# A change to a kernel

A Trainium2 kernel in Tile for eight cores. Each change is traced through the code before it is run; then its result is given, and at the end why.

## The inputs

From the reference program:

~~~python
kernel_name = 'mk_adaln_d1_jaxref_r4_396dff'
~~~

The reference program's inputs, by name, type and shape, before any split over the cores:

~~~text
L0_attn_x: bfloat16 [4, 1024, 256]
L0_attn_Wq: bfloat16 [256, 256]
L0_attn_bq: bfloat16 [256]
L0_attn_Wk: bfloat16 [256, 256]
L0_attn_bk: bfloat16 [256]
L0_attn_Wv: bfloat16 [256, 256]
L0_attn_bv: bfloat16 [256]
L0_attn_Wo: bfloat16 [256, 256]
L0_attn_bo: bfloat16 [256]
L0_ffn_wf: bfloat16 [256, 256]
L0_ffn_uf: bfloat16 [256, 256]
L0_ffn_bf: bfloat16 [256]
L0_ffn_wi: bfloat16 [256, 256]
L0_ffn_ui: bfloat16 [256, 256]
L0_ffn_bi: bfloat16 [256]
L0_ffn_wc: bfloat16 [256, 256]
L0_ffn_uc: bfloat16 [256, 256]
L0_ffn_bc: bfloat16 [256]
L0_ffn_wo: bfloat16 [256, 256]
L0_ffn_uo: bfloat16 [256, 256]
L0_ffn_bo: bfloat16 [256]
L0_ffn_in_c: bfloat16 [256]
L0_c: bfloat16 [4, 256]
L0_wmod: bfloat16 [256, 1536]
~~~

## The kernel

This version passes the check below.

~~~python
from concourse import mybir
import concourse.bass as bass
from concourse.masks import make_identity
F32 = mybir.dt.float32
BF = mybir.dt.bfloat16
ACT = mybir.ActivationFunctionType
ALU = mybir.AluOpType
AX = mybir.AxisListType
ET = mybir.EngineType
GROUPS = [list(range(8))]
EPS = 1e-5
SHIFT = 1.7 / 12.8
R_MIN, R_MAX = 1e-30, 1e28
ENGS = {ET.PE, ET.Activation, ET.DVE, ET.SP, ET.Pool}
def input_shard_spec():
    ab = ("core_a", "core_b")
    return {
        "L0_attn_x": (ab, None, None),
        "L0_c": (ab, None),
        "L0_attn_Wq": ("hbm", None),
        "L0_attn_Wk": ("hbm", None),
        "L0_attn_Wv": ("hbm", None),
        "L0_attn_bq": ("hbm",),
        "L0_attn_bv": ("hbm",),
    }
def flat(ap):
    n = len(ap.shape)
    names = " ".join("abcdef"[: n - 1])
    return ap.rearrange(f"p {names} -> p ({names})")
def kernel(tc, ins, outs):
    nc = tc.nc
    with (
        tc.sbuf_pool(name="const", bufs=1) as cp,
        tc.sbuf_pool(name="stage", bufs=2) as stp,
        tc.sbuf_pool(name="probs", bufs=4) as pp,
        tc.sbuf_pool(name="ph2", bufs=2) as p2,
        tc.psum_pool(name="psS", bufs=2) as psS,
        tc.psum_pool(name="psA", bufs=2) as psA,
        tc.psum_pool(name="psW", bufs=2) as psW,
    ):
        with tc.manual_schedule(engines=ENGS):
            miss, repeat = body(tc, nc, ins, outs[0], cp, stp, pp, p2, psS, psA, psW)
        redo = nc.values_load(miss[0:1, 0:1], min_val=0, max_val=1)
        with tc.If(redo > 0):
            repeat()
def body(tc, nc, ins, out, cp, stp, pp, p2, psS, psA, psW):
    x_d = ins["L0_attn_x"]
    row = lambda nm: ins[nm].rearrange("(o f) -> o f", o=1)
    xt = cp.tile([128, 8, 256], BF, name="xt")
    c_row = cp.tile([1, 256], BF, name="c_row")
    wmod = cp.tile([128, 2, 1536], BF, name="wmod")
    wmod_d = ins["L0_wmod"].rearrange("(k p) f -> p k f", p=128)
    wraw = {nm: cp.tile([128, 256], BF, name=f"{nm}_raw") for nm in ("Wk", "Wq", "Wv")}
    bq_row = cp.tile([1, 2, 4, 32], BF, name="bq_row")
    bvp = cp.tile([128, 128], BF, name="bvp")
    nc.vector.memset(bq_row[:], 0.0)
    def load_x(t, n):
        nc.sync.dma_start(out=xt[:, t : t + n, :], in_=x_d[0, 128 * t : 128 * (t + n), :].rearrange("(t p) f -> p t f", p=128))
    load_x(0, 2)
    nc.scalar.dma_start(out=c_row[:], in_=ins["L0_c"][:, :])
    load_x(2, 2)
    nc.scalar.dma_start(out=wmod[:, :, 0:512], in_=wmod_d[:, :, 0:512])
    nc.sync.dma_start(out=wraw["Wk"][:], in_=ins["L0_attn_Wk"][:, :])
    nc.sync.dma_start(out=wraw["Wq"][:], in_=ins["L0_attn_Wq"][:, :])
    nc.sync.dma_start(out=wraw["Wv"][:], in_=ins["L0_attn_Wv"][:, :])
    nc.sync.dma_start(
        out=bq_row[:, :, :, 0:16],
        in_=ins["L0_attn_bq"].rearrange("(o g j i) -> o g j i", o=1, g=2, j=4),
    )
    load_x(4, 4)
    nc.sync.dma_start(out=bvp[:], in_=row("L0_attn_bv").broadcast_to([128, 128]))
    xs2 = cp.tile([64, 2, 8, 256], BF, name="xs2")
    nc.sync.dma_start(out=xs2[:], in_=x_d[0, :, :].rearrange("(i s p) f -> p i s f", i=2, s=8))
    nc.sync.dma_start(out=wmod[:, :, 512:1536], in_=wmod_d[:, :, 512:1536])
    wo_a = cp.tile([128, 2, 256], BF, name="wo_a")
    nc.sync.dma_start(out=wo_a[:], in_=ins["L0_attn_Wo"].rearrange("(c p) f -> p c f", p=128))
    boB = cp.tile([4, 256], BF, name="boB")
    nc.sync.dma_start(out=boB[:], in_=row("L0_attn_bo").broadcast_to([4, 256]))
    wf_raw = {}
    for nm in ("wi", "wc", "wf", "wo", "ui", "uc", "uf", "uo"):
        w = cp.tile([128, 2, 256], BF, name=f"{nm}_raw")
        nc.sync.dma_start(out=w[:], in_=ins["L0_ffn_" + nm].rearrange("(c p) f -> p c f", p=128))
        wf_raw[nm] = w
    frow = cp.tile([128, 4, 256], BF, name="frow")
    inc_row = cp.tile([1, 256], BF, name="inc_row")
    ident = cp.tile([128, 128], BF, name="ident")
    make_identity(nc, ident[:])
    mhalf = cp.tile([128, 8], F32, name="mhalf")
    nc.gpsimd.memset(mhalf[:], -0.5)
    ones = cp.tile([128, 128], BF, name="ones")
    nc.vector.memset(ones[:], 1.0)
    wz = cp.tile([128, 512], BF, name="wz")
    nc.vector.memset(wz[:], 0.0)
    selmask = cp.tile([128, 128], BF, name="selmask")
    nc.vector.memset(selmask[:], 0.0)
    kmask = cp.tile([128, 2], F32, name="kmask")
    nc.vector.memset(kmask[:], 0.0)
    for j in range(4):
        nc.vector.memset(selmask[32 * j : 32 * j + 16, 32 * j + 16 : 32 * j + 17], -SHIFT)
        nc.vector.memset(kmask[32 * j : 32 * j + 32, j % 2 : j % 2 + 1], 1.0)
    wT = {nm: cp.tile([128, 2, 2, 4, 32], BF, name=f"{nm}T") for nm in ("Wk", "Wq")}
    nc.vector.memset(wT["Wk"][:], 0.0)
    nc.vector.memset(wT["Wq"][:], 0.0)
    attZ = [cp.tile([128, 1088], BF, name=f"attZ{i}") for i in range(2)]
    for a in attZ:
        nc.vector.memset(a[:], 0.0)
    nc.vector.memset(frow[:], 0.0)
    gpad = cp.tile([128, 2, 256], BF, name="gpad")
    boga = cp.tile([128, 256], BF, name="boga")
    nc.vector.memset(gpad[:], 0.0)
    nc.vector.memset(boga[:], 0.0)
    th = cp.tile([1, 256], F32, name="th")
    nc.scalar.activation(th[:], c_row[:], ACT.Tanh, scale=0.5)
    sil = cp.tile([1, 256], BF, name="sil")
    hc = cp.tile([1, 256], F32, name="hc")
    nc.scalar.activation(hc[:], c_row[:], ACT.Copy, scale=0.5)
    nc.vector.scalar_tensor_tensor(sil[:], th[:], 1.0, hc[:], op0=ALU.add, op1=ALU.mult)
    krow = cp.tile([128, 1], F32, name="krow")
    xn = cp.tile([128, 8, 256], BF, name="xn")
    hT = [cp.tile([128, 1024], BF, name=f"hT{d}") for d in range(2)]
    st = cp.tile([128, 8, 6], F32, name="st")
    mv = cp.tile([128, 8, 2], F32, name="mv")
    rs = cp.tile([128, 8], F32, name="rs")
    modA = cp.tile([128, 4], F32, name="modA")
    def ln_stats(p):
        for t in (2 * p, 2 * p + 1):
            nc.vector.bn_stats(st[:, t, :], xt[:, t, :])
        for t in (2 * p, 2 * p + 1):
            nc.vector.bn_aggr(mv[:, t, :], st[:, t, :])
        r = rs[:, 2 * p : 2 * p + 2]
        nc.vector.tensor_scalar(r, mv[:, 2 * p : 2 * p + 2, 1], EPS, None, op0=ALU.add)
        nc.gpsimd.tensor_tensor(r, r, mhalf[:, 0:2], op=ALU.pow)
    def ln_apply(p, eng=nc.vector):
        for t in (2 * p, 2 * p + 1):
            eng.tensor_scalar(xn[:, t, :], xt[:, t, :], mv[:, t, 0:1], rs[:, t : t + 1], op0=ALU.subtract, op1=ALU.mult)
    def h_transpose(p, pool, tag, act=False):
        if act:
            pts = [pool.tile([128, 2, 128], BF, name=tag)[:] for _ in range(2)]
        else:
            one = pool.tile([128, 2, 2, 128], BF, name=tag)
            pts = [one[:, 0], one[:, 1]]
        for d in range(2):
            for t in range(2):
                nc.tensor.transpose(pts[d][:, t, :], xn[:, 2 * p + t, 128 * d : 128 * d + 128], ident[:])
        for d in range(2):
            pt = pts[d]
            dst = hT[d][:, 256 * p : 256 * p + 256]
            if act and d == 0:
                nc.scalar.activation(dst, flat(pt), ACT.Identity, scale=modA[:, 2 + d : 3 + d], bias=modA[:, d : d + 1])
            else:
                nc.vector.tensor_scalar(dst, flat(pt), modA[:, 2 + d : 3 + d], modA[:, d : d + 1], op0=ALU.mult, op1=ALU.add)
    def warm(n):
        ps = psS.tile([128, 2, 512], F32, name="S")
        for _ in range(n):
            nc.tensor.matmul(ps[:, 0, :], lhsT=ones[:], rhs=wz[:], start=True, stop=True)
    warm(7)
    ps = psA.tile([128, 512], F32, name="acc")
    for k in range(2):
        nc.tensor.matmul(ps[:, k : k + 1], lhsT=sil[0:1, 128 * k : 128 * k + 128], rhs=ones[0:1, 0:1], start=True, stop=True)
    scT = cp.tile([128, 2], BF, name="scT")
    nc.scalar.activation(scT[:], ps[:, 0:2], ACT.Copy)
    warm(2)
    ln_stats(0)
    ln_stats(1)
    nc.vector.reduce_sum(krow[:], ident[:, 16:128:32], axis=AX.X)
    ln_apply(0)
    ln_apply(1)
    ps = psA.tile([128, 512], F32, name="acc")
    for m in range(4):
        for k in range(2):
            nc.tensor.matmul(ps[:, m : m + 1], lhsT=wmod[:, k, 128 * m : 128 * m + 128], rhs=scT[:, k : k + 1], start=(k == 0), stop=(k == 1))
    nc.scalar.activation(modA[:, 0:2], ps[:, 0:2], ACT.Copy)
    nc.scalar.activation(modA[:, 2:4], ps[:, 2:4], ACT.Copy, bias=1.0)
    awk = cp.tile([128, 2, 2, 4, 32], BF, name="awk")
    def turn_w(nm):
        pt = psW.tile([128, 2, 128], BF, name="w")
        for d in range(2):
            nc.tensor.transpose(pt[:, d, :], wraw[nm][:, 128 * d : 128 * d + 128], ident[:])
        src = pt[:].rearrange("p d (g j i) -> p g d j i", g=2, j=4)
        for d in range(2):
            nc.scalar.activation(wT[nm][:, :, d, :, 0:16], src[:, :, d], ACT.Copy)
    turn_w("Wk")
    nc.scalar.activation(awk[:], wT["Wk"][:], ACT.Abs)
    warm(2)
    h_transpose(0, psA, "acc", act=True)
    turn_w("Wq")
    wvT = cp.tile([128, 2, 128], BF, name="wvT")
    pt = psS.tile([128, 2, 128], BF, name="S")
    for d in range(2):
        nc.tensor.transpose(pt[:, d, :], wraw["Wv"][:, 128 * d : 128 * d + 128], ident[:])
    nc.vector.tensor_copy(wvT[:], pt[:])
    warm(1)
    h_transpose(1, psA, "acc", act=True)
    ps = psW.tile([128, 512], F32, name="w")
    for g in range(2):
        nc.tensor.matmul(ps[:, 2 + g : 3 + g], lhsT=bq_row[0:1, g].rearrange("o j i -> o (j i)"), rhs=ones[0:1, 0:1], start=True, stop=True)
    for g in range(2):
        for d in range(2):
            nc.tensor.matmul(ps[:, g : g + 1], lhsT=awk[:, g, d].rearrange("p j i -> p (j i)"), rhs=ones[:, 0:1], start=(d == 0), stop=(d == 1))
    kb = cp.tile([128, 4], F32, name="kb")
    nc.vector.tensor_copy(kb[:], ps[:, 0:4])
    bqc = kb[:, 2:4]
    bq4 = cp.tile([128, 2], F32, name="bq4")
    nc.vector.tensor_scalar(bq4[:], bqc, 0.25, None, op0=ALU.mult)
    sel = cp.tile([128, 2, 128], BF, name="sel")
    for g in range(2):
        nc.vector.tensor_scalar(sel[:, g, :], selmask[:], kb[:, g : g + 1], None, op0=ALU.mult)
    kX = [cp.tile([128, 1024], BF, name=f"kX{g}") for g in range(2)]
    qX = [cp.tile([128, 1024], BF, name=f"qX{g}") for g in range(2)]
    kZ = [cp.tile([128, 1024], BF, name=f"kZ{pr}") for pr in range(4)]
    vaug = cp.tile([128, 8, 8, 17], BF, name="vaug")
    nc.gpsimd.memset(vaug[:, :, :, 16:17], 1.0)
    rowmask = cp.tile([128, 1], F32, name="rowmask")
    def wcol(nm, g, d):
        return wT[nm][:, g, d].rearrange("p j i -> p (j i)")
    def k_proj(g, lh, pool, tag):
        pk = pool.tile([128, 512], F32, name=tag)
        for d in range(2):
            nc.tensor.matmul(pk[:], lhsT=wcol("Wk", g, d), rhs=hT[d][:, 512 * lh : 512 * lh + 512], start=(d == 0), stop=(d == 1))
        return pk
    def k_evac(g, lh, pk):
        nc.vector.tensor_scalar(kX[g][:, 512 * lh : 512 * lh + 512], pk[:], krow[:], None, op0=ALU.add)
    def k_mask(pr, lh, eng=nc.vector):
        sl = slice(512 * lh, 512 * lh + 512)
        eng.tensor_scalar(kZ[pr][:, sl], kX[pr // 2][:, sl], kmask[:, pr % 2 : pr % 2 + 1], None, op0=ALU.mult)
    def q_proj(g, qb, pool, tag, act=False):
        pq = pool.tile([128, 512], F32, name=tag)
        sl = slice(512 * qb, 512 * qb + 512)
        for d in range(2):
            nc.tensor.matmul(pq[:], lhsT=wcol("Wq", g, d), rhs=hT[d][:, sl], start=(d == 0), stop=(d == 1))
        yield 1
        aq = stp.tile([128, 512], BF, name="aq")
        if act:
            nc.scalar.activation(aq[:], pq[:], ACT.Abs, bias=bqc[:, g : g + 1])
        else:
            ab = stp.tile([128, 512], BF, name="aqb")
            nc.vector.tensor_scalar(ab[:], pq[:], bqc[:, g : g + 1], None, op0=ALU.add)
            nc.vector.scalar_tensor_tensor(aq[:], ab[:], -1.0, ab[:], op0=ALU.mult, op1=ALU.max)
        yield 1
        nc.tensor.matmul(pq[:], lhsT=sel[:, g, :], rhs=aq[:], start=False, stop=True, skip_group_check=True)
        if act and g == 0:
            nc.scalar.activation(qX[g][:, sl], pq[:], ACT.Identity, scale=0.25, bias=bq4[:, g : g + 1])
        else:
            nc.vector.tensor_scalar(qX[g][:, sl], pq[:], bqc[:, g : g + 1], 0.25, op0=ALU.add, op1=ALU.mult)
        yield 1
    def v_proj(half, pool, tag):
        pv = pool.tile([128, 4, 128], F32, name=tag)
        for t in range(4):
            kt = 4 * half + t
            for d in range(2):
                nc.tensor.matmul(pv[:, t, :], lhsT=hT[d][:, 128 * kt : 128 * kt + 128], rhs=wvT[:, d, :], start=(d == 0), stop=(d == 1))
        nc.vector.tensor_tensor(
            vaug[:, 4 * half : 4 * half + 4, :, 0:16],
            pv[:].rearrange("p t (h i) -> p t h i", i=16),
            bvp[:].rearrange("p (h i) -> p h i", i=16).unsqueeze(1).broadcast_to([128, 4, 8, 16]), op=ALU.add,
        )
        if half == 0:
            nc.vector.tensor_scalar(vaug[0:1, 0, :, 0:16], vaug[0:1, 0, :, 0:16], 0.5, None, op0=ALU.mult)
    qg = [q_proj(0, 0, psW, "w", act=True), q_proj(1, 0, psW, "w", act=True)]
    next(qg[0])
    pk = k_proj(0, 0, psA, "acc")
    next(qg[0])
    ln_stats(2)
    k_evac(0, 0, pk)
    k_mask(0, 0)
    next(qg[1])
    v_proj(0, psA, "acc")
    next(qg[0])
    next(qg[1])
    ln_apply(2)
    rall = cp.tile([128, 2, 4, 2, 4], F32, name="rall")
    St, Pt = {}, {}
    atn = {}
    accs = {}
    def emit_S(units, u):
        if u >= len(units):
            return
        qb, pr, kt = units[u]
        S = St[u] = psS.tile([128, 2, 512], F32, name="S")
        for hh in range(2):
            sl = slice(64 * hh, 64 * hh + 64)
            nc.tensor.matmul(S[:, hh, :], lhsT=kZ[pr][sl, 128 * kt : 128 * kt + 128], rhs=qX[pr // 2][sl, 512 * qb : 512 * qb + 512], start=True, stop=True)
    def emit_exp(u):
        P = Pt[u] = pp.tile([128, 2, 512], BF, name="P")
        nc.scalar.activation(P[:], St.pop(u)[:], ACT.Exp)
    def opens(units, u, trio):
        qb, pr, kt = units[u]
        return kt == 0 and not (trio and qb == 0 and pr in (1, 2))
    def emit_AV(units, u, trio):
        qb, pr, kt = units[u]
        P = Pt.pop(u)
        shared = trio and qb == 0 and pr < 3
        new = opens(units, u, trio)
        if new:
            accs[0 if shared else pr] = [psA.tile([128, 3, 2, 4, 17], F32, name="acc") for _ in range(2)]
        acc = [a[:, pr if shared else 0] for a in accs[0 if shared else pr]]
        for hh in range(2):
            h = 4 * (pr // 2) + pr % 2 + 2 * hh
            for qt in range(4):
                for kh in range(2):
                    sl = slice(64 * kh, 64 * kh + 64)
                    nc.tensor.matmul(
                        acc[kh][:, hh, qt, :], lhsT=P[sl, hh, 128 * qt : 128 * qt + 128], rhs=vaug[sl, kt, h, :],
                        start=(new and hh == 0 and qt == 0), stop=(kt == 7 and hh == 1 and qt == 3), skip_group_check=True,
                    )
        if kt == 7:
            if pr == 0:
                atn[qb] = p2.tile([128, 4, 128], BF, name="atn")
            part = stp.tile([128, 2, 4, 17], F32, name="part")
            nc.vector.tensor_copy(part[:], acc[1])
            nc.vector.tensor_tensor(part[:], part[:], acc[0], op=ALU.add)
            r = rall[:, qb, pr]
            nc.vector.reciprocal(r, part[:, :, :, 16])
            h = 4 * (pr // 2) + pr % 2
            nc.vector.tensor_tensor(
                atn[qb][:].rearrange("p t (h i) -> p h t i", i=16)[:, h : h + 3 : 2], part[:, :, :, 0:16],
                r.unsqueeze(3).broadcast_to([128, 2, 4, 16]), op=ALU.mult,
            )
    def send_att(qb):
        pt = psW.tile([128, 4, 128], BF, name="w")
        for qt in range(4):
            nc.tensor.transpose(pt[:, qt, :], atn[qb][:, qt, :], ident[:])
        attT = p2.tile([128, 512], BF, name="attT")
        nc.vector.tensor_copy(attT[:], flat(pt[:]))
        dst = attZ[qb][:, 64:1088].rearrange("p (r c) -> p r c", c=128)[:, :, 0:64]
        with tc.collective(replica_groups=GROUPS, shared_outs=[dst], sems=1) as cc:
            (sem,) = cc.sems
            inc = cc.remote_dma_broadcast_einops(
                dst, attT[:].rearrange("p (s l) -> p s l", s=8), remote_sem=sem, rearrange="R p S f -> S p R f",
            )
            cc.wait_inc(sem, inc, acquire=[dst])
    scs = cp.tile([128, 8, 2], BF, name="scs")
    scall = cp.tile([128, 8, 2], BF, name="scall")
    nc.gpsimd.tensor_copy(scs[:], scT[:].unsqueeze(1).broadcast_to([128, 8, 2]))
    xr = cp.tile([64, 2, 8, 256], BF, name="xr")
    xrow = cp.tile([128, 2, 2, 256], BF, name="xrow")
    with tc.collective(replica_groups=GROUPS, shared_outs=[xr[:], scall[:]], sems=1) as cc:
        (sem,) = cc.sems
        inc = cc.remote_dma_broadcast_einops(scall[:], scs[:], remote_sem=sem, rearrange="R p S f -> S p R f")
        for i in range(2):
            inc += cc.remote_dma_broadcast_einops(xr[:, i], xs2[:, i], remote_sem=sem, rearrange="R p S f -> S p R f")
        cc.wait_inc(sem, inc, acquire=[xr[:], scall[:]])
    for n, nm in enumerate(("bf", "bi", "bc", "bo")):
        nc.sync.dma_start(out=frow[0:1, n, :], in_=row("L0_ffn_" + nm))
    nc.sync.dma_start(out=inc_row[:], in_=row("L0_ffn_in_c"))
    xr_v = xr[:].rearrange("p i (b bb h) f -> bb h p i b f", b=2, bb=2)
    for bb in range(2):
        for i in range(2):
            nc.sync.dma_start(out=xrow[64 * bb : 64 * bb + 64, i], in_=xr_v[bb, 0][:, i])
    W2, ph = {}, {}
    def projections_rest():
        next(qg[1])
        k_mask(1, 0)
        yield 1
        ln_stats(3)
        yield 1
        p = k_proj(1, 0, psW, "w")
        k_evac(1, 0, p)
        k_mask(2, 0)
        yield 1
        h_transpose(2, psW, "w")
        ln_apply(3)
        yield 1
        yield 1
        h_transpose(3, psW, "w")
        yield 1
        yield 1
        p = k_proj(0, 1, psW, "w")
        k_evac(0, 1, p)
        k_mask(0, 1)
        yield 1
        k_mask(1, 1)
        v_proj(1, psW, "w")
        yield 1
        p = k_proj(1, 1, psW, "w")
        k_evac(1, 1, p)
        k_mask(2, 1)
        yield 1
        k_mask(3, 0)
        k_mask(3, 1)
        yield 1
    def q_rest():
        qs = [q_proj(g, 1, psW, "w") for g in range(2)]
        for order in ((0,), (0, 1), (1,), (), (0,), (1,)):
            for g in order:
                next(qs[g])
                yield 1
    def prep():
        scale = {"wi": 0.5, "wf": 0.5, "ui": 0.25, "uf": 0.25, "uc": 0.5, "uo": 0.5}
        sc4 = scall[:, 0::2, :]
        def turn(nm):
            raw = wo_a if nm == "Wo" else wf_raw[nm]
            pt = psW.tile([128, 2, 2, 128], BF, name="w")
            for i in range(2):
                for o in range(2):
                    nc.tensor.transpose(pt[:, i, o, :], raw[:, o, 128 * i : 128 * i + 128], ident[:])
            w = W2[nm] = cp.tile([128, 2, 256], BF, name=f"{nm}_T")
            nc.vector.tensor_scalar(flat(w[:]), flat(pt[:]), scale.get(nm, 1.0), None, op0=ALU.mult)
            if nm[0] == "u":
                h = W2[nm + "h"] = cp.tile([128, 2, 256], BF, name=f"{nm}_H")
                nc.gpsimd.tensor_scalar(flat(h[:]), flat(w[:]), 0.5, None, op0=ALU.mult)
        def ga_rows(n):
            ps = psW.tile([128, 2, 256], F32, name="w")
            for m in range(2):
                b = 2 * n + m
                nc.tensor.matmul(ps[:, m, :], lhsT=ident[:, b : b + 1].broadcast_to([128, 128]), rhs=gpad[:, 0, :], start=True, stop=True)
            gaB = stp.tile([128, 2, 256], BF, name="gaB")
            nc.vector.tensor_copy(gaB[:], ps[:])
            for m in range(2):
                nc.gpsimd.tensor_tensor(wob[:, 2 * n + m], W2["Wo"][:], gaB[:, m : m + 1, :].broadcast_to([128, 2, 256]), op=ALU.mult)
        turn("Wo")
        yield 1
        ps = psW.tile([4, 2, 256], F32, name="w")
        for n, col in enumerate((512, 1280)):
            for k in range(2):
                nc.tensor.matmul(ps[:, n, :], lhsT=sc4[:, :, k], rhs=wmod[:, k, col : col + 256], start=(k == 0), stop=(k == 1))
        yield 1
        sg = cp.tile([4, 2, 256], F32, name="sg")
        nc.vector.tensor_scalar(sg[:], ps[:], 0.0, -0.5, op0=ALU.is_ge, op1=ALU.add)
        ab = cp.tile([4, 2, 256], F32, name="ab")
        nc.vector.scalar_tensor_tensor(ab[:], sg[:], 4.0, ps[:], op0=ALU.mult, op1=ALU.mult)
        yield 1
        turn("wf")
        nc.vector.scalar_tensor_tensor(gpad[0:4], ab[:], 0.5, sg[:], op0=ALU.max, op1=ALU.mult)
        yield 1
        turn("wi")
        nc.vector.tensor_tensor(boga[0:4], boB[0:4], gpad[0:4, 0, :], op=ALU.mult)
        selb = W2["selb"] = cp.tile([128, 4, 64], BF, name="selb")
        nc.vector.tensor_copy(selb[:], ident[:, 0:4].unsqueeze(2).broadcast_to([128, 4, 64]))
        yield 1
        wob = W2["wob"] = cp.tile([128, 4, 2, 256], BF, name="wob")
        ga_rows(0)
        yield 1
        turn("wc")
        yield 1
        ga_rows(1)
        yield 1
        turn("wo")
        yield 1
        gbB = W2["gbB"] = cp.tile([128, 2, 256], BF, name="gbB")
        ps = psW.tile([128, 2, 256], F32, name="w")
        for b2 in range(2):
            nc.tensor.matmul(ps[:, b2, :], lhsT=selb[:, 2 * b2 : 2 * b2 + 2, :].rearrange("p b l -> p (b l)"), rhs=gpad[:, 1, :], start=True, stop=True)
        nc.vector.tensor_copy(gbB[:], ps[:])
        yield 1
        for nm in ("uf", "ui", "uc", "uo"):
            turn(nm)
            yield 1
        ps = psW.tile([128, 512], F32, name="w")
        for k in range(2):
            nc.tensor.matmul(ps[:, k : k + 1], lhsT=inc_row[0:1, 128 * k : 128 * k + 128], rhs=ones[0:1, 0:1], start=True, stop=True)
        for m in range(4):
            for k in range(2):
                nc.tensor.matmul(ps[:, 8 + 4 * m : 12 + 4 * m], lhsT=wmod[:, k, 768 + 128 * m : 896 + 128 * m], rhs=sc4[:, :, k], start=(k == 0), stop=(k == 1))
        e0 = W2["e0"] = cp.tile([128, 2, 64], BF, name="e0")
        nc.vector.tensor_scalar(e0[:], ps[:, 0:2].unsqueeze(2).broadcast_to([128, 2, 64]), 2.0, None, op0=ALU.mult)
        modB = W2["modB"] = cp.tile([128, 4, 4], F32, name="modB")
        nc.vector.tensor_copy(flat(modB[:])[:, 0:8], ps[:, 8:16])
        nc.vector.tensor_scalar(flat(modB[:])[:, 8:16], ps[:, 16:24], 1.0, None, op0=ALU.add)
        brow = W2["brow"] = cp.tile([128, 3, 256], BF, name="brow")
        nc.vector.tensor_scalar(brow[:, 0:2, :], frow[:, 0:2, :], 0.5, None, op0=ALU.mult)
        nc.vector.tensor_copy(brow[:, 2, :], frow[:, 2, :])
        brow0 = W2["brow0"] = cp.tile([128, 3, 256], BF, name="brow0")
        nc.vector.tensor_copy(brow0[:], brow[:])
        yield 1
        yield 1
        for lo, nms in ((0, ("uf", "ui")), (2, ("uc",))):
            ps = psW.tile([1, 2, 256], F32, name="w")
            for n, nm in enumerate(nms):
                for i in range(2):
                    nc.tensor.matmul(ps[:, n, :], lhsT=e0[:, i, 0:1], rhs=W2[nm][:, i, :], start=(i == 0), stop=(i == 1))
            nn = len(nms)
            nc.vector.tensor_tensor(brow0[0:1, lo : lo + nn, :], ps[:, 0:nn, :], brow[0:1, lo : lo + nn, :], op=ALU.add)
            yield 1
    def bank(kind):
        if kind == "S":
            return psS.tile([128, 2, 512], F32, name="S")[:, 0, :]
        if kind == "A":
            return psA.tile([128, 512], F32, name="acc")[:]
        return psW.tile([128, 512], F32, name="w")[:]
    def rows_in(piece, kind, act=False, slow=False):
        az = attZ[piece]
        st = p2.tile([128, 2, 6], F32, name="st2")
        mv = p2.tile([128, 2, 2], F32, name="mv2")
        rs = [p2.tile([128, 1], F32, name=f"rs2{b2}") for b2 in range(2)]
        x1 = p2.tile([128, 2, 256], F32, name="x1")
        x1n = [p2.tile([128, 256], BF, name=f"x1n{b2}") for b2 in range(2)]
        h2 = [p2.tile([128, 2, 128], BF, name=f"h2{b2}") for b2 in range(2)]
        ph[piece] = (h2, x1)
        ps = [bank(kind)[:, 0:256] for _ in range(2)]
        def own(b2):
            nc.tensor.matmul(ps[b2], lhsT=ident[:], rhs=xrow[:, piece, b2, :], start=True, stop=False, skip_group_check=True)
            nc.tensor.matmul(ps[b2], lhsT=W2["selb"][:, 2 * b2 : 2 * b2 + 2, :].rearrange("p b l -> p (b l)"), rhs=boga[:], start=False, stop=False, skip_group_check=True)
        def attended(b2):
            for bb in range(2):
                for hf in range(2):
                    R = 4 * b2 + 2 * bb + hf
                    o = 128 * R if bb else 128 * R + 64
                    nc.tensor.matmul(ps[b2], lhsT=az[:, o : o + 128], rhs=W2["wob"][:, 2 * b2 + bb, hf, :], start=False, stop=(bb == 1 and hf == 1), skip_group_check=True)
        def stats(b2):
            nc.vector.bn_stats(st[:, b2, :], ps[b2])
            nc.vector.bn_aggr(mv[:, b2, :], st[:, b2, :])
            nc.vector.tensor_scalar(rs[b2][:], mv[:, b2, 1:2], EPS, None, op0=ALU.add)
            nc.gpsimd.tensor_tensor(rs[b2][:], rs[b2][:], mhalf[:, 0:1], op=ALU.pow)
        def normal(b2):
            nc.vector.tensor_scalar(x1n[b2][:], ps[b2], mv[:, b2, 0:1], rs[b2][:], op0=ALU.subtract, op1=ALU.mult)
            if act:
                nc.scalar.activation(x1[:, b2, :], ps[b2], ACT.Copy)
            else:
                nc.vector.tensor_copy(x1[:, b2, :], ps[b2])
        def turned(b2):
            pt = psW.tile([128, 2, 128], BF, name="w")
            for i in range(2):
                nc.tensor.transpose(pt[:, i, :], x1n[b2][:, 128 * i : 128 * i + 128], ident[:])
            for bb in range(2):
                b = 2 * b2 + bb
                for i in range(2):
                    sl = slice(64 * bb, 64 * bb + 64)
                    nc.vector.tensor_scalar(
                        h2[b2][:, i, sl], pt[:, i, sl], W2["modB"][:, 2 + i, b : b + 1], W2["modB"][:, i, b : b + 1],
                        op0=ALU.mult, op1=ALU.add,
                    )
        own(0)
        if slow:
            yield 1
        own(1)
        yield 1
        attended(0)
        stats(0)
        yield 1
        attended(1)
        yield 1
        normal(0)
        yield 1
        if slow:
            yield 1
        turned(0)
        stats(1)
        yield 1
        yield 1
        normal(1)
        yield 1
        if slow:
            yield 1
        turned(1)
        yield 1
    def cell(piece, kind, split=False, flags=False, queue=None, slow=False):
        h2, x1 = ph[piece]
        gates = ("f", "i", "c")
        Gs = {}
        def g_x(b):
            G = Gs[b] = bank(kind)[:, 0:384].rearrange("p (n o l) -> p n o l", n=3, o=2)
            br = W2["brow" if b else "brow0"]
            for n, nm in enumerate(gates):
                for o in range(2):
                    osl = slice(128 * o, 128 * o + 128)
                    nc.tensor.matmul(G[:, n, o, :], lhsT=br[:, n, osl], rhs=ones[:, 0:64], start=(n == 0 and o == 0), stop=False, skip_group_check=True)
                    for i in range(2):
                        nc.tensor.matmul(
                            G[:, n, o, :], lhsT=W2["w" + nm][:, i, osl], rhs=h2[b // 2][:, i, 64 * (b % 2) : 64 * (b % 2) + 64],
                            start=False, stop=(b == 0 and i == 1), skip_group_check=True,
                        )
        def g_u(G, half, u):
            for n, nm in enumerate(gates):
                for o in range(2):
                    for i in range(2):
                        nc.tensor.matmul(
                            G[:, n, o, :], lhsT=W2["u" + nm + half][:, i, 128 * o : 128 * o + 128], rhs=u[:, i, :],
                            start=False, stop=(half == "" and i == 1), skip_group_check=True,
                        )
        g_x(0)
        yield 1
        if slow:
            yield 1
        e = W2["e0"]
        for b in range(4):
            G = Gs[b]
            if b:
                if split:
                    g_u(G, "h", u2)
                    g_u(G, "", u1)
                else:
                    g_u(G, "", e)
                yield 1
                if slow:
                    yield 1
            T = p2.tile([128, 3, 2, 64], F32, name="T")
            nc.scalar.activation(T[:, 0], G[:, 0], ACT.Tanh)
            nc.scalar.activation(T[:, 1:3], G[:, 1:3], ACT.Tanh)
            if b < 3:
                u1 = p2.tile([128, 2, 64], BF, name="u1")
                u2 = p2.tile([128, 2, 64], BF, name="u2")
                nc.vector.scalar_tensor_tensor(u2[:], T[:, 0], 1.0, e[:], op0=ALU.add, op1=ALU.mult)
                nc.vector.scalar_tensor_tensor(u1[:], T[:, 1], 1.0, T[:, 2], op0=ALU.add, op1=ALU.mult)
                e = p2.tile([128, 2, 64], F32 if split else BF, name=f"en{split}")
                nc.vector.scalar_tensor_tensor(e[:], u2[:], 0.5, u1[:], op0=ALU.mult, op1=ALU.add)
                if slow:
                    yield 1
                g_x(b + 1)
            else:
                H = bank(kind).rearrange("p (b f) -> p b f", b=2)
                nc.tensor.matmul(H, lhsT=ones[:], rhs=frow[:, 3:4, :].broadcast_to([128, 2, 256]), start=True, stop=False, skip_group_check=True)
                for b2 in range(2):
                    for i in range(2):
                        nc.tensor.matmul(H[:, b2, :], lhsT=h2[b2][:, i, :], rhs=W2["wo"][:, i, :], start=False, stop=False, skip_group_check=True)
                u1 = p2.tile([128, 2, 2, 64], BF, name="u1d")
                u2 = p2.tile([128, 2, 2, 64], BF, name="u2d")
                for bb in range(2):
                    nc.vector.scalar_tensor_tensor(u2[:, :, bb], T[:, 0], 1.0, e[:], op0=ALU.add, op1=ALU.mult)
                for bb in range(2):
                    nc.vector.scalar_tensor_tensor(u1[:, :, bb], T[:, 1], 1.0, T[:, 2], op0=ALU.add, op1=ALU.mult)
                if slow:
                    while not ended:
                        yield 1
            yield 1
        for half, u in (("h", u2), ("", u1)):
            for i in range(2):
                nc.tensor.matmul(
                    H, lhsT=flat(u[:])[:, 128 * i : 128 * i + 128], rhs=W2["uo" + half][:, i : i + 1, :].broadcast_to([128, 2, 256]),
                    start=False, stop=(half == "" and i == 1), skip_group_check=True,
                )
        yield 1
        y = [p2.tile([128, 256], BF, name="y0"), p2.tile([128, 258], BF, name="y1")]
        ya = [p2.tile([128, 8, 256], BF, name="ya0"), p2.tile([128, 8, 258], BF, name="ya1")]
        tt = p2.tile([128, 2, 256], BF, name="tt")
        for b2 in range(2):
            nc.scalar.activation(tt[:, b2], H[:, b2, :], ACT.Tanh)
        if flags:
            nc.vector.tensor_copy(y[1][:, 256:258], W2["good"][:].broadcast_to([128, 2]))
        else:
            nc.vector.memset(y[1][:, 256:258], 0.0)
        for b2 in range(2):
            nc.vector.tensor_tensor(tt[:, b2], tt[:, b2], W2["gbB"][:, b2], op=ALU.mult)
            nc.vector.tensor_tensor(y[b2][:, 0:256], tt[:, b2], x1[:, b2], op=ALU.add)
        with tc.collective(replica_groups=GROUPS, shared_outs=[ya[0][:], ya[1][:]], sems=2) as cc:
            incs = [
                cc.remote_dma_broadcast_einops(ya[b2][:], y[b2][:], remote_sem=cc.sems[b2], repeat="R p f -> S p R f")
                for b2 in range(2)
            ]
            for b2 in range(2):
                cc.wait_inc(cc.sems[b2], incs[b2], acquire=[ya[b2][:]])
        yield 1
        od = out.rearrange("(b bb) (i r p) f -> i bb b p r f", bb=2, i=2, r=8)
        for b2 in range(2):
            for bb in range(2):
                q = nc.scalar if queue and bb else nc.sync
                q.dma_start(out=od[piece, bb, b2], in_=ya[b2][64 * bb : 64 * bb + 64, :, 0:256])
        W2["ya"] = ya[1]
        yield 1
    def count_good():
        lim = cp.tile([128, 4], F32, name="lim")
        good = cp.tile([128, 1], BF, name="good")
        rv = rall[:].rearrange("p a b c d -> p (a b c d)")
        nc.vector.tensor_reduce(lim[:, 0:1], rv, axis=AX.X, op=ALU.min)
        nc.vector.tensor_reduce(lim[:, 1:2], rv, axis=AX.X, op=ALU.max)
        nc.vector.tensor_scalar(lim[:, 2:3], lim[:, 0:1], R_MIN, None, op0=ALU.is_ge)
        nc.vector.tensor_scalar(lim[:, 3:4], lim[:, 1:2], R_MAX, None, op0=ALU.is_le)
        okb = cp.tile([128, 1], BF, name="okb")
        nc.vector.tensor_tensor(okb[:], lim[:, 2:3], lim[:, 3:4], op=ALU.mult)
        W2["okb"], W2["good"] = okb, good
    def sum_good():
        ps = psA.tile([128, 512], F32, name="acc")
        nc.tensor.matmul(ps[:, 0:1], lhsT=ones[:], rhs=W2["okb"][:], start=True, stop=True)
        nc.vector.tensor_copy(W2["good"][:], ps[:, 0:1])
    def side():
        yield from projections_rest()
        yield from q_rest()
        yield from prep()
        while not ready:
            yield 1
        yield 1
        yield 1
        send_att(0)
        for _ in range(4):
            yield 1
        yield from rows_in(0, "W", slow=True)
        yield from cell(0, "W", slow=True)
    def true_max_shift():
        nc.vector.tensor_scalar(rowmask[:], krow[:], -1.0, 1.0, op0=ALU.mult, op1=ALU.add)
        mx = cp.tile([128, 4, 128], BF, name="mx")
        m1 = cp.tile([128, 1], F32, name="m1")
        nc.vector.memset(mx[:], 0.0)
        for g in range(2):
            nc.vector.tensor_scalar(qX[g][:], qX[g][:], rowmask[:], None, op0=ALU.mult)
            for qb in range(2):
                for qt in range(4):
                    for j in range(4):
                        S = psS.tile([128, 2, 512], F32, name="S")
                        o = 512 * qb + 128 * qt
                        rows = slice(64 * (j // 2), 64 * (j // 2) + 64)
                        for kh in range(2):
                            nc.tensor.matmul(S[:, kh, :], lhsT=qX[g][rows, o : o + 128], rhs=kZ[2 * g + j % 2][rows, 512 * kh : 512 * kh + 512], start=True, stop=True)
                        nc.vector.tensor_reduce(m1[:], flat(S[:]), axis=AX.X, op=ALU.max)
                        nc.vector.tensor_scalar(mx[:, qt, 32 * j + 16 : 32 * j + 17], m1[:], -1.0, None, op0=ALU.mult)
                pt = psW.tile([128, 4, 128], BF, name="w")
                for qt in range(4):
                    nc.tensor.transpose(pt[:, qt, :], mx[:, qt, :], ident[:])
                sl = slice(512 * qb, 512 * qb + 512)
                nc.vector.tensor_tensor(qX[g][:, sl], qX[g][:, sl], flat(pt[:]), op=ALU.add)
    ready, ended = [], []
    halves = lambda qb: [(qb, pr, kt) for k0 in (0, 4) for pr in range(3) for kt in range(k0, k0 + 4)]
    whole = lambda qb, *prs: [(qb, pr, kt) for pr in prs for kt in range(8)]
    def attention(units, sg, trio=False):
        emit_S(units, 0)
        next(sg, None)
        emit_S(units, 1)
        behind = []
        for u in range(len(units)):
            emit_exp(u)
            emit_S(units, u + 2)
            behind.append(u)
            if not (u and opens(units, u, trio)):
                for v in behind:
                    emit_AV(units, v, trio)
                behind = []
            next(sg, None)
            if units[u] == (0, 3, 7):
                ready.append(1)
            if not trio and units[u] == (0, 3, 7):
                send_att(0)
        ended.append(1)
        send_att(1)
    first = side()
    attention(halves(0) + whole(0, 3) + whole(1, 0, 1, 2, 3), first, trio=True)
    for _ in first:
        pass
    rows, second = rows_in(1, "A", act=True), None
    for turn in "rdwrrwrrr1" + "1r1r1" + "11s1":
        if turn == "r":
            next(rows)
        elif turn == "d":
            count_good()
        elif turn == "s":
            sum_good()
        elif turn == "w":
            warm(5)
        else:
            second = second or cell(1, "S", split=True, flags=True, queue=1)
            next(second)
    for _ in second:
        pass
    cnt = cp.tile([128, 1], F32, name="cnt")
    miss = cp.tile([128, 1], mybir.dt.int32, name="miss")
    nc.vector.tensor_reduce(cnt[:], W2["ya"][:, :, 256], axis=AX.X, op=ALU.min)
    nc.vector.tensor_scalar(miss[:], cnt[:], 127.5, None, op0=ALU.is_lt)
    def repeat():
        true_max_shift()
        attention(whole(0, 0, 1, 2, 3) + whole(1, 0, 1, 2, 3), iter(()))
        for piece in range(2):
            for _ in rows_in(piece, "A"):
                pass
            for _ in cell(piece, "S"):
                pass
    return miss, repeat
~~~

## The check

Each version is built for the chip and then run in the instruction-level simulator with its race detector on. The run must end, and the outputs must be finite and agree with the reference within bounds. A version can fail by a data race, a semaphore race, a deadlock, NaN or inf, wrong values, a read of memory that it has not written, or a refusal by the build. The simulator fills memory that was never written with NaN and refuses most reads of bytes that still belong to an earlier tile. Tile gives a tile its slot at its first write; tiles of one tag take their slots in the order in which the code first writes them, while other ready work may be reordered; a deadlock over slots is found when the kernel is built.

## Change 1, to the kernel above

~~~diff
--- before.py
+++ after.py
@@ -264,8 +264,8 @@
     k_evac(0, 0, pk)
     k_mask(0, 0)
     next(qg[1])
+    next(qg[0])
     v_proj(0, psA, "acc")
-    next(qg[0])
     next(qg[1])
     ln_apply(2)
     rall = cp.tile([128, 2, 4, 2, 4], F32, name="rall")
@@ -286,19 +286,22 @@
     def opens(units, u, trio):
         qb, pr, kt = units[u]
         return kt == 0 and not (trio and qb == 0 and pr in (1, 2))
+    def last(qb, pr):
+        return qb == 1 and pr == 3
     def emit_AV(units, u, trio):
         qb, pr, kt = units[u]
         P = Pt.pop(u)
         shared = trio and qb == 0 and pr < 3
         new = opens(units, u, trio)
         if new:
-            accs[0 if shared else pr] = [psA.tile([128, 3, 2, 4, 17], F32, name="acc") for _ in range(2)]
+            accs[0 if shared else pr] = [psA.tile([128, 3, 2, 4, 17], F32, name="acc") for _ in range(1 if last(qb, pr) else 2)]
         acc = [a[:, pr if shared else 0] for a in accs[0 if shared else pr]]
+        split = 1 if last(qb, pr) else 2
         for hh in range(2):
             h = 4 * (pr // 2) + pr % 2 + 2 * hh
             for qt in range(4):
-                for kh in range(2):
-                    sl = slice(64 * kh, 64 * kh + 64)
+                for kh in range(split):
+                    sl = slice(128 // split * kh, 128 // split * (kh + 1))
                     nc.tensor.matmul(
                         acc[kh][:, hh, qt, :], lhsT=P[sl, hh, 128 * qt : 128 * qt + 128], rhs=vaug[sl, kt, h, :],
                         start=(new and hh == 0 and qt == 0), stop=(kt == 7 and hh == 1 and qt == 3), skip_group_check=True,
@@ -306,9 +309,13 @@
         if kt == 7:
             if pr == 0:
                 atn[qb] = p2.tile([128, 4, 128], BF, name="atn")
-            part = stp.tile([128, 2, 4, 17], F32, name="part")
-            nc.vector.tensor_copy(part[:], acc[1])
-            nc.vector.tensor_tensor(part[:], part[:], acc[0], op=ALU.add)
+            if split == 1:
+                part = acc[0]
+            else:
+                both = stp.tile([128, 2, 4, 17], F32, name="part")
+                nc.vector.tensor_copy(both[:], acc[1])
+                nc.vector.tensor_tensor(both[:], both[:], acc[0], op=ALU.add)
+                part = both[:]
             r = rall[:, qb, pr]
             nc.vector.reciprocal(r, part[:, :, :, 16])
             h = 4 * (pr // 2) + pr % 2
@@ -508,10 +515,12 @@
                 nc.scalar.activation(x1[:, b2, :], ps[b2], ACT.Copy)
             else:
                 nc.vector.tensor_copy(x1[:, b2, :], ps[b2])
-        def turned(b2):
+        def turn(b2):
             pt = psW.tile([128, 2, 128], BF, name="w")
             for i in range(2):
                 nc.tensor.transpose(pt[:, i, :], x1n[b2][:, 128 * i : 128 * i + 128], ident[:])
+            return pt
+        def modulate(b2, pt):
             for bb in range(2):
                 b = 2 * b2 + bb
                 for i in range(2):
@@ -520,44 +529,61 @@
                         h2[b2][:, i, sl], pt[:, i, sl], W2["modB"][:, 2 + i, b : b + 1], W2["modB"][:, i, b : b + 1],
                         op0=ALU.mult, op1=ALU.add,
                     )
-        own(0)
         if slow:
-            yield 1
-        own(1)
-        yield 1
-        attended(0)
-        stats(0)
-        yield 1
-        attended(1)
-        yield 1
-        normal(0)
-        yield 1
-        if slow:
-            yield 1
-        turned(0)
-        stats(1)
-        yield 1
-        yield 1
-        normal(1)
-        yield 1
-        if slow:
-            yield 1
-        turned(1)
-        yield 1
+            own(0)
+            yield 1
+            own(1)
+            yield 1
+            attended(0)
+            stats(0)
+            yield 1
+            attended(1)
+            yield 1
+            normal(0)
+            yield 1
+            yield 1
+            modulate(0, turn(0))
+            stats(1)
+            yield 1
+            yield 1
+            normal(1)
+            yield 1
+            yield 1
+            modulate(1, turn(1))
+            yield 1
+        else:
+            own(0)
+            own(1)
+            yield 1
+            attended(0)
+            attended(1)
+            stats(0)
+            stats(1)
+            yield 1
+            normal(0)
+            yield 1
+            pt = turn(0)
+            normal(1)
+            modulate(0, pt)
+            yield 1
+            modulate(1, turn(1))
+            yield 1
     def cell(piece, kind, split=False, flags=False, queue=None, slow=False):
         h2, x1 = ph[piece]
         gates = ("f", "i", "c")
         Gs = {}
-        def g_x(b):
+        def g_bias(b):
             G = Gs[b] = bank(kind)[:, 0:384].rearrange("p (n o l) -> p n o l", n=3, o=2)
             br = W2["brow" if b else "brow0"]
-            for n, nm in enumerate(gates):
+            for n in range(3):
                 for o in range(2):
-                    osl = slice(128 * o, 128 * o + 128)
-                    nc.tensor.matmul(G[:, n, o, :], lhsT=br[:, n, osl], rhs=ones[:, 0:64], start=(n == 0 and o == 0), stop=False, skip_group_check=True)
-                    for i in range(2):
+                    nc.tensor.matmul(G[:, n, o, :], lhsT=br[:, n, 128 * o : 128 * o + 128], rhs=ones[:, 0:64], start=(n == 0 and o == 0), stop=False, skip_group_check=True)
+        def g_x(b):
+            for i in range(2):
+                for n, nm in enumerate(gates):
+                    for o in range(2):
                         nc.tensor.matmul(
-                            G[:, n, o, :], lhsT=W2["w" + nm][:, i, osl], rhs=h2[b // 2][:, i, 64 * (b % 2) : 64 * (b % 2) + 64],
+                            Gs[b][:, n, o, :], lhsT=W2["w" + nm][:, i, 128 * o : 128 * o + 128], rhs=h2[b // 2][:, i, 64 * (b % 2) : 64 * (b % 2) + 64],
                             start=False, stop=(b == 0 and i == 1), skip_group_check=True,
                         )
         def g_u(G, half, u):
@@ -568,6 +594,8 @@
                             G[:, n, o, :], lhsT=W2["u" + nm + half][:, i, 128 * o : 128 * o + 128], rhs=u[:, i, :],
                             start=False, stop=(half == "" and i == 1), skip_group_check=True,
                         )
+        g_bias(0)
+        yield 1
         g_x(0)
         yield 1
         if slow:
@@ -596,6 +624,7 @@
                 nc.vector.scalar_tensor_tensor(e[:], u2[:], 0.5, u1[:], op0=ALU.mult, op1=ALU.add)
                 if slow:
                     yield 1
+                g_bias(b + 1)
                 g_x(b + 1)
             else:
                 H = bank(kind).rearrange("p (b f) -> p b f", b=2)
@@ -605,26 +634,26 @@
                         nc.tensor.matmul(H[:, b2, :], lhsT=h2[b2][:, i, :], rhs=W2["wo"][:, i, :], start=False, stop=False, skip_group_check=True)
                 u1 = p2.tile([128, 2, 2, 64], BF, name="u1d")
                 u2 = p2.tile([128, 2, 2, 64], BF, name="u2d")
-                for bb in range(2):
-                    nc.vector.scalar_tensor_tensor(u2[:, :, bb], T[:, 0], 1.0, e[:], op0=ALU.add, op1=ALU.mult)
-                for bb in range(2):
-                    nc.vector.scalar_tensor_tensor(u1[:, :, bb], T[:, 1], 1.0, T[:, 2], op0=ALU.add, op1=ALU.mult)
-                if slow:
-                    while not ended:
-                        yield 1
-            yield 1
+                twice = lambda ap: ap.unsqueeze(2).broadcast_to([128, 2, 2, 64])
+                nc.vector.scalar_tensor_tensor(u2[:], twice(T[:, 0]), 1.0, twice(e[:]), op0=ALU.add, op1=ALU.mult)
+                nc.vector.scalar_tensor_tensor(u1[:], twice(T[:, 1]), 1.0, twice(T[:, 2]), op0=ALU.add, op1=ALU.mult)
+                while slow and not ended:
+                    yield 1
+            if b < 3 or not slow:
+                yield 1
         for half, u in (("h", u2), ("", u1)):
             for i in range(2):
                 nc.tensor.matmul(
                     H, lhsT=flat(u[:])[:, 128 * i : 128 * i + 128], rhs=W2["uo" + half][:, i : i + 1, :].broadcast_to([128, 2, 256]),
                     start=False, stop=(half == "" and i == 1), skip_group_check=True,
                 )
-        yield 1
+        yield 2
         y = [p2.tile([128, 256], BF, name="y0"), p2.tile([128, 258], BF, name="y1")]
         ya = [p2.tile([128, 8, 256], BF, name="ya0"), p2.tile([128, 8, 258], BF, name="ya1")]
         tt = p2.tile([128, 2, 256], BF, name="tt")
         for b2 in range(2):
             nc.scalar.activation(tt[:, b2], H[:, b2, :], ACT.Tanh)
+        yield 2
         if flags:
             nc.vector.tensor_copy(y[1][:, 256:258], W2["good"][:].broadcast_to([128, 2]))
         else:
@@ -639,14 +668,14 @@
             ]
             for b2 in range(2):
                 cc.wait_inc(cc.sems[b2], incs[b2], acquire=[ya[b2][:]])
-        yield 1
+        yield 2
         od = out.rearrange("(b bb) (i r p) f -> i bb b p r f", bb=2, i=2, r=8)
         for b2 in range(2):
             for bb in range(2):
                 q = nc.scalar if queue and bb else nc.sync
                 q.dma_start(out=od[piece, bb, b2], in_=ya[b2][64 * bb : 64 * bb + 64, :, 0:256])
         W2["ya"] = ya[1]
-        yield 1
+        yield 2
     def count_good():
         lim = cp.tile([128, 4], F32, name="lim")
         good = cp.tile([128, 1], BF, name="good")
@@ -722,10 +751,9 @@
         send_att(1)
     first = side()
     attention(halves(0) + whole(0, 3) + whole(1, 0, 1, 2, 3), first, trio=True)
-    for _ in first:
-        pass
-    rows, second = rows_in(1, "A", act=True), None
-    for turn in "rdwrrwrrr1" + "1r1r1" + "11s1":
+    rows = rows_in(1, "A", act=True)
+    second = cell(1, "S", split=True, flags=True, queue=1)
+    for turn in "00wr1wrrr1r10110d1s1":
         if turn == "r":
             next(rows)
         elif turn == "d":
@@ -733,9 +761,11 @@
         elif turn == "s":
             sum_good()
         elif turn == "w":
-            warm(5)
+            warm(4)
+        elif turn == "0":
+            while next(first, 2) < 2:
+                pass
         else:
-            second = second or cell(1, "S", split=True, flags=True, queue=1)
             next(second)
     for _ in second:
         pass
~~~

### Trace

1. Hunks in order.
- `next(qg[0])` moves ahead of `v_proj(0, …)` (tag "w", `qX[0]`).
- `last(qb, pr)`: pair (1,3) takes one "acc" tile and K=128 matmuls.
- For that pair `part` is PSUM `acc[0]`, with no SBUF sum.
- `turned` splits into `turn` and `modulate`. The fast `rows_in` has 5 yields.
- `g_x` splits into `g_bias` and `g_x`, with the i loop outermost and one new yield.
- Two loops over `bb` become one `scalar_tensor_tensor` each, through `twice`.
- The cell tail yields 2.
- The driver interleaves `first`, `rows` and `second` by "00wr1wrrr1r10110d1s1"; `warm(4)`.

2. Does `qg[0]`'s third stage read something `v_proj` made? It runs `nc.tensor.matmul(pq[:], lhsT=sel[:, g, :], rhs=aq[:], …)` and then evacuates. `sel` and `bq4` are written before `k_proj`, and `aq` by the second `next(qg[0])`. `qg[0]` still gets 3 calls; `qg[1]` gets 2 here and its third in `projections_rest`. The two pq tiles fill the two "w" slots. Nothing from `v_proj` is read.

3. The last pair. With split = 1, `sl = slice(0, 128)`, so P is [128 x 128] and vaug [128 x 17], giving [128 x 17]. This equals the sum of the two former 64-row halves. At kt=0, hh=0, qt=0 `start` clears the bank's bits; the other seven column groups find clear bits and overwrite; kt=1..7 add. Row bytes are 3·2·4·17·4 = 1632, under 2048. Only acc[0] is indexed, since kh is 0.

4. Operands of the evacuation. `nc.vector.reciprocal(r, part[:, :, :, 16])` reads PSUM and writes SBUF fp32. The following multiply has one PSUM tensor and one SBUF tensor (`r` broadcast). The Trainium skill says a VectorE instruction may take at most one tensor input from PSUM, so one is legal. Both reads come after the kt=7 matmuls of that tile, and Tile orders them by dependence.

5. "acc" slots after an odd allocation. Pair (1,2) takes slots 0 and 1 and pair (1,3) takes one. Row tiles ps[0] and ps[1] follow. Whichever slot is asked for, its readers (evacuations of pairs 2 and 3) stand earlier in the code. `sum_good` takes another "acc" at "s", after all five r, so both ps tiles have had their last reads in `normal`. No cycle forms.

6. Where is `first` when attention ends? Units: 24+8+32 = 64, so 65 `next` calls. Side yields: projections 11, q_rest 6 (17), prep 18 (35). `ready` is appended after call 33, so it is set by then. Two more make 37, four make 41, slow rows add 11 (52). The cell gives 53 (`g_bias`), 54, 55; b=0: 56, 57; b=1: 58 to 61; b=2: 62 to 65. Call 65 stops just after `g_x(3)`, with G3 live in one "w" slot. `send_att(1)` writes its transpose into the other, freed by earlier tanh reads. A hold of both slots at that point would deadlock; only one is held.

7. Run the driver. The first "0" runs `g_u`, tanh, H, u1d/u2d and the uo matmuls, since `ended` is set and `if b < 3 or not slow` skips the yield; it stops at the first `yield 2`. H may take G3's slot, whose tanh reads precede. The second "0" does tanh of H. The third does y, the collective and wait. The fourth does the output DMAs and `W2["ya"]`. Four zeros, four yields of 2: exact. Prep is finished by the first one, so `selb`, `wob`, `modB`, `brow` exist before the first r.

8. `rows` gets 1+3+1 = 5 calls for 5 yields, with no StopIteration. The first "1" comes after the first r, so `ph[1]` is set when `h2, x1 = ph[piece]` executes. It runs only `g_bias(0)`. The second "1", `g_x(0)`, comes after the fourth r, where `modulate(0, pt)` wrote h2[0]. The fifth r writes h2[1] before the third "1"; h2[1] is first read at `g_x(2)`. "d" precedes "s", and `good` is read only in the final loop. Piece 1 sets `W2["ya"]` last, so `miss` reads the flagged tile.

9. "S" slots: warm, G0, warm, G1. `g_bias(1)` is written after tanh of G0 and warm tiles have no readers, so either slot frees. G2, G3 and H follow their predecessor's tanh likewise. In PSUM, `start` at (n,o) = (0,0) clears bits; the other five bias groups overwrite; all `g_x` writes add. No later start hits that bank while it is open, because the second warm has its own slot.

10. p2 tags with two slots: x1, h2, tt, y, ya are one per piece. Piece 1's T, u1, u2 reuse slots whose readers in piece 0 stood in the first "0" or earlier. u1d is one per piece too. Names: `turn` inside `rows_in` is local and does not meet the driver's loop variable.

11. `twice(T[:, 0])` is [128,2,2,64] with free steps 64, 0, 1; `twice(e[:])` alike. Output u2d is dense, and the values equal those of the two old instructions. Do three free dimensions fit `scalar_tensor_tensor`? The old code never used more than two with it; `tensor_tensor` uses three at atn. The Trainium skill gives three 3-D patterns for the tensor-tensor layout, with no room for an immediate, and does not state this instruction's layout. The question stays open; no printed line refuses it.

12. `repeat` uses the same fast rows with "A" and cells with "S". `slow` is false, so every loop yields, and the 2s are ignored.

13. Weighing: slot order, call counts, accumulation flags and operands all close. The riskiest new access is piece 1's rows and cell running amid piece 0's tail, closed by the two leading zeros, which read H before any r. The `twice` pattern is the only open doubt, a build refusal. The forecast is a pass.

Verdict before the run: it passes the check (chance of passing: 68 in 100).

### Result

The version was refused by the build.

~~~text
AssertionError: scalar_tensor_tensor: in0 lowers to [[384, 128], [64, 2], [0, 2], [1, 64]], which has 3 free dimensions of more than one element; the compiler back end takes at most two besides the partition dimension (contiguous dimensions merge: slice or rearrange the operand so that they do, or issue one scalar_tensor_tensor per outer index) (the compiler back end: "ScalarTensorTensor instruction requires 2D or 3D inputs")
~~~

## Trying a fix

Step 11 left this open. The refused in0 is `twice(T[:, 0])`: 384 is T's row, and 2, 2, 64 give three free dimensions where two are allowed. `twice(e[:])` and both `u1` inputs share the slip. Inserting `bb` prevents merging; one instruction per `bb` avoids this for both outputs.

~~~diff
--- before.py
+++ after.py
@@ -635,7 +635,8 @@
                 u1 = p2.tile([128, 2, 2, 64], BF, name="u1d")
                 u2 = p2.tile([128, 2, 2, 64], BF, name="u2d")
-                twice = lambda ap: ap.unsqueeze(2).broadcast_to([128, 2, 2, 64])
-                nc.vector.scalar_tensor_tensor(u2[:], twice(T[:, 0]), 1.0, twice(e[:]), op0=ALU.add, op1=ALU.mult)
-                nc.vector.scalar_tensor_tensor(u1[:], twice(T[:, 1]), 1.0, twice(T[:, 2]), op0=ALU.add, op1=ALU.mult)
+                for bb in range(2):
+                    nc.vector.scalar_tensor_tensor(u2[:, :, bb], T[:, 0], 1.0, e[:], op0=ALU.add, op1=ALU.mult)
+                for bb in range(2):
+                    nc.vector.scalar_tensor_tensor(u1[:, :, bb], T[:, 1], 1.0, T[:, 2], op0=ALU.add, op1=ALU.mult)
                 while slow and not ended:
                     yield 1
~~~

Each input now merges to one run of 128 elements and each output has two free dimensions, the form that the passing kernel used. The values and tiles are unchanged, and no yield moves. The refusal came during the build, so the new interleaving, the single accumulator of pair (1,3) and the slot order have not yet run. Their counts and orders close in the trace, which leaves a moderate risk of a hidden second fault. Chance of passing: 84 in 100.

The patched version passed the check.

The run confirms that the per-`bb` form builds and that the rest of change 1 passes with it; the patched version was not run on a chip. No hunk was tested alone. The patch cures the fault, adds no ordering device and gives up the merging of four instructions into two. The other printed `scalar_tensor_tensor` calls need no mending.

## Why change 1 failed

The builder takes at most two free dimensions of more than one element in an operand of `scalar_tensor_tensor`. The limit comes from the build's own message, which counts the partition dimension in "2D or 3D inputs". Before the change the loop over `bb` kept these lines legal: it put the repetition in the instruction count, so that no operand carried a zero step between its two real dimensions.

On a chip. The build refuses this version, so no program exists and nothing reaches a chip.

The trace in hindsight. Step 11 was at the right line and did not follow it to the end. It wrote the free steps "64, 0, 1", asked whether three free dimensions fit, and left the question open with "no printed line refuses it"; step 13 then let the absence of a stated limit become a pass. Step 11 also compared with the three free dimensions of `tensor_tensor` at `atn`, although that is another instruction.

The printed code gave a hint, though not a proof: the old kernel issued one `scalar_tensor_tensor` per `bb`, while some `tensor_scalar` and `tensor_tensor` calls take broadcasts. The step's own remark that the three 3-D patterns leave no room for an immediate pointed to a different layout, which called for a higher chance of refusal.

Step 6 counts 18 yields for `prep`, and the printed body agrees: ten up to `gbB`, four in the loop over the `u` weights, two after `brow0`, two in the last loop. The patched version keeps the driver and this count, and it passed.

To carry over. When an operand of a `scalar_tensor_tensor` is sliced, rearranged or broadcast, for example to merge per-index calls, write each operand as [step, count] pairs, merge the contiguous ones, and count what is left: the builder takes at most two free dimensions of more than one element. A zero step placed between two formerly contiguous dimensions makes three.
